# A change to a kernel

A Trainium2 kernel in Tile for eight cores. Each change is traced through the code before it is run; then its result is given, and at the end why.

## The inputs

From the reference program:

~~~python
kernel_name = 'mk_perceiver_d1_seqx_r2_db2112'
~~~

The reference program's inputs, by name, type and shape, before any split over the cores:

~~~text
x: bfloat16 [8, 128, 512]
ctx_1024: bfloat16 [8, 2048, 512]
L0_xattn_Wq: bfloat16 [512, 16, 64]
L0_xattn_bq: bfloat16 [16, 64]
L0_xattn_Wk: bfloat16 [512, 16, 64]
L0_xattn_bk: bfloat16 [16, 64]
L0_xattn_Wv: bfloat16 [512, 16, 64]
L0_xattn_bv: bfloat16 [16, 64]
L0_xattn_Wo: bfloat16 [16, 64, 512]
L0_xattn_bo: bfloat16 [512]
L0_attn_Wq: bfloat16 [512, 512]
L0_attn_bq: bfloat16 [512]
L0_attn_Wk: bfloat16 [512, 512]
L0_attn_bk: bfloat16 [512]
L0_attn_Wv: bfloat16 [512, 512]
L0_attn_bv: bfloat16 [512]
L0_attn_Wo: bfloat16 [512, 512]
L0_attn_bo: bfloat16 [512]
L0_ffn_wg: bfloat16 [512, 8]
L0_ffn_W1: bfloat16 [8, 512, 2048]
L0_ffn_b1: bfloat16 [8, 2048]
L0_ffn_W2: bfloat16 [8, 2048, 512]
L0_ffn_b2: bfloat16 [8, 512]
~~~

## The kernel

This version passes the check below.

~~~python
import numpy as np
import concourse.bass as bass
from concourse import mybir
BF = mybir.dt.bfloat16
F32 = mybir.dt.float32
AF = mybir.ActivationFunctionType
ALU = mybir.AluOpType
AX = mybir.AxisListType
CORES = ("core_a", "core_b", "hbm")
P = 128
D = 512
S = 2048
F = 2048
E = 8
CAP = 161
CW = 81
CT = ((0, 81), (81, 80))
N_SINK = 20
def input_shard_spec():
    return {
        "x": (CORES, None, None),
        "ctx_1024": (CORES, None, None),
        "L0_ffn_W1": (CORES, None, None),
        "L0_ffn_b1": (CORES, None),
        "L0_ffn_W2": (CORES, None, None),
        "L0_ffn_b2": (CORES, None),
    }
def kernel(tc, ins, outs):
    nc = tc.nc
    out = outs[0]
    x_d = ins["x"]
    ctx_d = ins["ctx_1024"]
    pid_table = nc.inline_tensor(
        np.repeat(np.arange(8, dtype=np.float32)[:, None], P, axis=1), name="pid_table"
    )
    with (
        tc.sbuf_pool(name="const", bufs=1) as cst,
        tc.sbuf_pool(name="wts", bufs=1) as wts,
        tc.sbuf_pool(name="small", bufs=1) as sm,
    ):
        ident = cst.tile([P, P], BF, name="ident")
        nc.gpsimd.memset(ident[:], 1.0)
        nc.gpsimd.affine_select(ident[:], ident[:], [[-1, P]], ALU.is_equal, 0.0, base=0, channel_multiplier=1)
        ones = cst.tile([P, P], BF, name="ones")
        nc.vector.memset(ones[:], 1.0)
        warm = cst.tile([P, 512], BF, name="warm")
        nc.gpsimd.memset(warm[:], 1.0)
        tri = cst.tile([P, P], BF, name="tri")
        nc.gpsimd.affine_select(tri[:], ones[:], [[1, P]], ALU.is_ge, 0.0, base=0, channel_multiplier=-1)
        neghalf = cst.tile([P, 1], F32, name="neghalf")
        nc.vector.memset(neghalf[:], -0.5)
        selp = cst.tile([P, 4, P], BF, name="selp")
        nrm = cst.tile([P, 2, P], BF, name="nrm")
        iota8 = cst.tile([P, 8], BF, name="iota8")
        iotac = cst.tile([P, CAP], BF, name="iotac")
        cidx = cst.tile([P, 16], F32, name="cidx")
        identf = cst.tile([P, P], F32, name="identf")
        def late_constants():
            nc.gpsimd.memset(selp[:], 1.0)
            nc.gpsimd.affine_select(selp[:], selp[:], [[-1, 4], [0, P]], ALU.is_equal, 0.0, base=0, channel_multiplier=1)
            nc.gpsimd.memset(nrm[:], 0.0)
            nc.gpsimd.iota(iota8[:], [[1, 8]], base=0, channel_multiplier=0, allow_small_or_imprecise_dtypes=True)
            nc.gpsimd.iota(iotac[:], [[1, CAP]], base=1, channel_multiplier=0, allow_small_or_imprecise_dtypes=True)
            nc.gpsimd.iota(cidx[:], [[CAP, 8], [CW, 2]], base=1, channel_multiplier=1, allow_small_or_imprecise_dtypes=True)
            nc.gpsimd.tensor_copy(identf[:], ident[:])
        bg_pool = tc.sbuf_pool(name="big", bufs=1)
        with bg_pool as bg:
            ctxT = [bg.tile([P, 4, 512], BF, name="ctxT%d" % c) for c in range(4)]
            wk = bg.tile([P, 4, 1024], BF, name="wk")
            wv = bg.tile([P, 4, 1024], BF, name="wv")
            wq = bg.tile([P, 4, 1024], BF, name="wq")
            xt = cst.tile([P, D], BF, name="xt")
            rows = cst.tile([40, P], BF, name="rows")
            brow = cst.tile([1, 5, D], BF, name="brow")
            pidc = cst.tile([P, 1], F32, name="pidc")
            def cload(c, r0_, r1):
                nc.sync.dma_start_transpose(ctxT[c][:, :, r0_:r1], ctx_d[0, c * 512 + r0_:c * 512 + r1, :])
            def wload(eng, t, nm, c0, c1):
                eng.dma_start(t[:, :, c0:c1],
                              ins[nm].rearrange("(c p) h k -> p c (h k)", p=P)[:, :, c0:c1])
            rowk = cst.tile([8, P], BF, name="rowk")
            cload(0, 0, 256)
            cload(0, 256, 512)
            wload(nc.sync, wv, "L0_xattn_Wv", 0, 256)
            for c in range(1, 4):
                cload(c, 0, 512)
            nc.scalar.dma_start(rowk[:], ins["L0_xattn_bk"][:, :].flatten().rearrange("(b p) -> b p", p=P))
            wload(nc.scalar, wk, "L0_xattn_Wk", 0, 256)
            nc.scalar.dma_start(xt[:], x_d[0])
            for i, nm in enumerate(("L0_xattn_bo", "L0_attn_bv", "L0_attn_bo", "L0_attn_bq", "L0_attn_bk")):
                nc.scalar.dma_start(brow[:, i, :], ins[nm][:].rearrange("(a d) -> a d", a=1))
            r0 = 0
            bias_at = {}
            for key, src, n in (("bq", ins["L0_xattn_bq"][:, :].flatten(), 8), ("bv", ins["L0_xattn_bv"][:, :].flatten(), 8),
                                ("b1", ins["L0_ffn_b1"][0], 16), ("b2", ins["L0_ffn_b2"][0], 4), ("bo2", ins["L0_attn_bo"][:], 4)):
                nc.gpsimd.dma_start(rows[r0:r0 + n, :], src.rearrange("(b p) -> b p", p=P))
                bias_at[key] = r0
                r0 += n
            NB = r0
            wload(nc.sync, wq, "L0_xattn_Wq", 0, 512)
            for c0, c1 in ((256, 512), (512, 1024)):
                wload(nc.sync, wk, "L0_xattn_Wk", c0, c1)
                wload(nc.sync, wv, "L0_xattn_Wv", c0, c1)
            wload(nc.sync, wq, "L0_xattn_Wq", 512, 1024)
            wo = wts.tile([P, 8, D], BF, name="wo")
            nc.sync.dma_start(wo[:], ins["L0_xattn_Wo"][:, :, :].rearrange("(b two) k d -> (two k) b d", two=2))
            aw = {}
            for nm in ("Wq", "Wk", "Wv", "Wo"):
                aw[nm] = wts.tile([P, 4, D], BF, name="aw" + nm)
                nc.sync.dma_start(aw[nm][:], ins["L0_attn_" + nm].rearrange("(c p) d -> p c d", p=P))
            wg = wts.tile([P, 4, E], BF, name="wg")
            nc.sync.dma_start(wg[:], ins["L0_ffn_wg"].rearrange("(c p) e -> p c e", p=P))
            wact = cst.tile([P, 1], F32, name="wact")
            nc.scalar.activation(wact[:], ones[:, 0:1], AF.Exp)
            pid = nc.gpsimd.partition_id()
            nc.gpsimd.dma_start(pidc[:], pid_table[bass.ds(pid, 1), :].rearrange("a p -> p a"))
            late_constants()
            lt8 = cst.tile([P, 8], BF, name="lt8")
            nc.gpsimd.tensor_scalar(lt8[:], iota8[:], pidc[:], None, ALU.is_lt)
            x1 = sm.tile([P, D], F32, name="x1")
            xn2 = sm.tile([P, D], BF, name="xn2")
            V = bg.tile([P, 16, 16, 65], BF, name="V")
            nc.gpsimd.memset(V[:, :, :, 64:65], 1.0)
            qT = bg.tile([P, 8, P], BF, name="qT")
            sums = sm.tile([P, 16], F32, name="sums")
            def ln_stats(xin, nm):
                st = sm.tile([P, 6], F32, name="st" + nm)
                mv = sm.tile([P, 2], F32, name="mv" + nm)
                rs = sm.tile([P, 2], F32, name="rs" + nm)
                nc.vector.bn_stats(st[:], xin)
                nc.vector.bn_aggr(mv[:], st[:])
                nc.vector.tensor_scalar(rs[:, 0:1], mv[:, 1:2], 1e-5, None, ALU.add)
                nc.gpsimd.tensor_tensor(rs[:, 1:2], rs[:, 0:1], neghalf[:], ALU.pow)
                return mv, rs
            def ln_apply(xin, xn_out, mv, rs):
                for h0 in (0, D // 2):
                    nc.vector.tensor_scalar(xn_out[:, h0:h0 + D // 2], xin[:, h0:h0 + D // 2], mv[:, 0:1], rs[:, 1:2],
                                            ALU.subtract, ALU.mult)
            def layernorm(xin, xn_out, nm):
                mv, rs = ln_stats(xin, nm)
                ln_apply(xin, xn_out, mv, rs)
                return rs
            with (
                tc.psum_pool(name="ps1", bufs=2) as ps,
                tc.sbuf_pool(name="kts", bufs=3) as kp,
                tc.sbuf_pool(name="pts", bufs=2) as pp,
            ):
                bcol = cst.tile([P, 64], F32, name="bcol")
                bcolk = cst.tile([P, 8], F32, name="bcolk")
                bo4 = cst.tile([P, 4, P], BF, name="bo4")
                wg2 = cst.tile([P, 4, 2 * E], BF, name="wg2")
                wog2 = cst.tile([P, 4, 2 * E], BF, name="wog2")
                def bias(nm, j):
                    o = bias_at[nm] + j
                    return bcol[:, o:o + 1]
                xn = bg.tile([P, D], BF, name="xn")
                xnT = bg.tile([P, 4, P], BF, name="xnT")
                KT, PT, AO, AT = {}, {}, {}, {}
                def kproj_mm(hp, sc, parts=((0, 512),)):
                    kps = ps.tile([P, 512], F32, tag="mm", name="kps")
                    for a0, a1 in parts:
                        for k in range(4):
                            nc.tensor.matmul(kps[:, a0:a1], wk[:, k, hp * P:(hp + 1) * P], ctxT[sc][:, k, a0:a1],
                                             start=(k == 0), stop=(k == 3))
                    return kps
                def kproj_out(hp, sc, kps):
                    if sc == 0:
                        KT[hp] = kp.tile([P, S], BF, name="kt")
                    nc.vector.tensor_scalar(KT[hp][:, sc * 512:(sc + 1) * 512], kps[:], bcolk[:, hp:hp + 1], None, ALU.add)
                def kproj(hp, sc):
                    kproj_out(hp, sc, kproj_mm(hp, sc))
                def vproj(hp, sc, eng="v"):
                    pv_ = ps.tile([P, 4, P], F32, tag="mm", name="pv")
                    for j in range(4):
                        sb = sc * 4 + j
                        for k in range(4):
                            nc.tensor.matmul(pv_[:, j, :], ctxT[sc][:, k, j * P:(j + 1) * P], wv[:, k, hp * P:(hp + 1) * P],
                                             start=(k == 0), stop=(k == 3))
                    dst = V[:, sc * 4:(sc + 1) * 4, 2 * hp:2 * hp + 2, 0:64]
                    src = pv_[:].rearrange("p j (h d) -> p j h d", d=64)
                    if eng == "v":
                        nc.vector.tensor_copy(dst, src)
                    else:
                        nc.scalar.copy(dst, src)
                def qproj(g, tag):
                    qp = ps.tile([P, 4, P], F32, tag=tag, name="qp", bufs=1)
                    for i in range(4):
                        hp = g * 4 + i
                        for k in range(4):
                            nc.tensor.matmul(qp[:, i, :], wq[:, k, hp * P:(hp + 1) * P], xnT[:, k, :],
                                             start=(k == 0), stop=(k == 3))
                    o = bias_at["bq"] + g * 4
                    nc.vector.tensor_tensor(qT[:, g * 4:(g + 1) * 4, :], qp[:],
                                            bcol[:, o:o + 4].rearrange("p (b a) -> p b a", a=1).to_broadcast([P, 4, P]),
                                            ALU.add)
                def scores(hp, sgs):
                    if sgs[0] == 0:
                        PT[hp] = pp.tile([P, 2, 16, P], BF, name="pt")
                    for sg in sgs:
                        sp = ps.tile([P, 2, 512], F32, tag="st", name="sp")
                        for j in range(4):
                            sb = sg * 4 + j
                            for h in range(2):
                                nc.tensor.matmul(sp[:, h, j * P:(j + 1) * P],
                                                 KT[hp][h * 64:(h + 1) * 64, sb * P:(sb + 1) * P],
                                                 qT[h * 64:(h + 1) * 64, hp, :], start=True, stop=True)
                        nc.scalar.activation(PT[hp][:, :, sg * 4:(sg + 1) * 4, :],
                                             sp[:].rearrange("p h (j q) -> p h j q", q=P), AF.Exp, scale=0.125)
                def pv(hp, by_group=False):
                    op = ps.tile([P, 2, 65], F32, tag="o", name="op", bufs=1)
                    if by_group:
                        seq = [(h, sb) for sg in range(4) for h in range(2) for sb in range(sg * 4, sg * 4 + 4)]
                    else:
                        seq = [(h, sb) for h in range(2) for sb in range(16)]
                    for h, sb in seq:
                        nc.tensor.matmul(op[:, h, :], PT[hp][:, h, sb, :], V[:, sb, 2 * hp + h, :],
                                         start=(sb == 0 and (h == 0 or not by_group)), stop=(sb == 15),
                                         skip_group_check=by_group)
                    nc.vector.tensor_copy(sums[:, 2 * hp:2 * hp + 2], op[:, :, 64])
                    rec = sm.tile([P, 2], F32, name="rec", bufs=2)
                    nc.vector.reciprocal(rec[:], op[:, :, 64])
                    AO[hp] = sm.tile([P, 2, 64], BF, name="ao", bufs=2)
                    nc.vector.tensor_tensor(AO[hp][:], op[:, :, 0:64],
                                            rec[:].rearrange("p (h a) -> p h a", a=1).to_broadcast([P, 2, 64]), ALU.mult)
                def attn_t(hp):
                    tp = ps.tile([P, P], BF, tag="o", name="tpa", bufs=1)
                    nc.tensor.transpose(tp[:], AO[hp][:].rearrange("p h d -> p (h d)"), ident[:])
                    AT[hp] = sm.tile([P, P], BF, name="at", bufs=2)
                    nc.vector.tensor_scalar(AT[hp][:], tp[:], bias("bv", hp), None, ALU.add)
                def wo_acc(xo, hp):
                    nc.tensor.matmul(xo[:], AT[hp][:], wo[:, hp, :], start=False, stop=(hp == 7))
                def xo_begin(full=True):
                    xo = ps.tile([P, D], F32, tag="xo", name="xo", bufs=1)
                    nc.tensor.matmul(xo[:], ident[:], xt[:], start=True, stop=False)
                    if full:
                        nc.tensor.matmul(xo[:], ones[0:1, :], brow[:, 0, :], start=False, stop=False)
                    return xo
                layernorm(xt, xn, "a")
                with tc.manual_schedule(engines={mybir.EngineType.PE}):
                    wu = ps.tile([P, 512], F32, tag="xo", name="wu", bufs=1)
                    for i in range(34):
                        nc.tensor.matmul(wu[:, 0:P], ones[:], ones[:], start=True, stop=True)
                    bps = ps.tile([P, 64], BF, tag="o", name="bps", bufs=1)
                    kps = kproj_mm(0, 0, ((0, 256), (256, 512)))
                    nc.tensor.transpose(bps[:, 0:8], rowk[:], ident[0:8, 0:8])
                    nc.vector.tensor_copy(bcolk[:], bps[:, 0:8])
                    kproj_out(0, 0, kps)
                    for c in range(4):
                        if c == 0:
                            kproj(1, 0)
                        else:
                            kproj(0, c)
                        vproj(0, c, "s")
                        if 0 < c < 3:
                            kproj(1, c)
                        if c == 1:
                            tp = ps.tile([P, 4, P], BF, tag="o", name="tpx", bufs=1)
                            for k in range(4):
                                nc.tensor.transpose(tp[:, k, :], xn[:, k * P:(k + 1) * P], ident[:])
                            nc.vector.tensor_copy(xnT[:], tp[:])
                            bps = ps.tile([P, 64], BF, tag="xo", name="bps2", bufs=1)
                            nc.tensor.transpose(bps[:, 0:NB], rows[:], ident[0:NB, 0:NB])
                            nc.vector.tensor_copy(bcol[:, 0:NB], bps[:, 0:NB])
                            o = bias_at["bo2"]
                            nc.gpsimd.tensor_copy(bo4[:], bcol[:, o:o + 4].rearrange("p (b a) -> p b a", a=1).to_broadcast([P, 4, P]))
                    qproj(0, "o")
                    kproj(1, 3)
                    xo = xo_begin()
                    for hp in range(8):
                        ks = [(kproj, hp + 2, sc) for sc in range(4)] if hp + 2 < 8 else []
                        vs_ = [(vproj, hp, sc) for sc in range(4)] if hp >= 1 else []
                        if not ks:
                            ks, vs_ = vs_[:2], vs_[2:]
                        scores(hp, (0, 1))
                        for i, (f, p_, sc) in enumerate(ks):
                            f(p_, sc)
                            if i == 0 and hp >= 2:
                                attn_t(hp - 2)
                        if hp >= 2:
                            wo_acc(xo, hp - 2)
                        if hp == 7:
                            pv(6)
                        scores(hp, (2, 3))
                        if hp == 0:
                            qproj(1, "o")
                        if hp == 3:
                            gm = ps.tile([P, E], F32, tag="o", name="gm", bufs=1)
                            for k in range(4):
                                nc.tensor.matmul(gm[:], ones[:], wg[:, k, :], start=(k == 0), stop=(k == 3))
                            gms = sm.tile([P, E], F32, name="gms")
                            nc.scalar.mul(gms[:], gm[:], 1.0 / D)
                            wgc = sm.tile([P, 4, E], F32, name="wgc")
                            nc.gpsimd.tensor_tensor(wgc[:], wg[:], gms[:].rearrange("p (a e) -> p a e", a=1).to_broadcast([P, 4, E]),
                                                    ALU.subtract)
                            nc.gpsimd.tensor_copy(wg2[:, :, 0:E], wgc[:])
                            nc.gpsimd.tensor_tensor(wg2[:, :, E:2 * E], wgc[:], wg2[:, :, 0:E], ALU.subtract)
                        for i, (f, p_, sc) in enumerate(vs_):
                            f(p_, sc)
                            if i == 0 and hp == 7:
                                attn_t(6)
                        if 1 <= hp < 7:
                            pv(hp - 1)
                    wo_acc(xo, 6)
                    pv(7, by_group=True)
                    ok = sm.tile([P, 16], F32, name="ok")
                    ok2 = sm.tile([P, 16], F32, name="ok2")
                    cnt = sm.tile([P, 1], F32, name="cnt")
                    cntb = sm.tile([P, 1], BF, name="cntb")
                    nc.vector.tensor_scalar(ok[:], sums[:], 1e-20, None, ALU.is_ge)
                    nc.vector.scalar_tensor_tensor(ok2[:], sums[:], 1e30, ok[:], ALU.is_le, ALU.mult, accum_out=cnt[:])
                    nc.vector.tensor_copy(cntb[:], cnt[:])
                    awoT = sm.tile([P, 4, 4, P], BF, name="awoT")
                    def wo_t(j):
                        tp = ps.tile([P, 4, P], BF, tag="mm", name="tpw")
                        for c in range(4):
                            nc.tensor.transpose(tp[:, c, :], aw["Wo"][:, c, j * P:(j + 1) * P], ident[:])
                        nc.scalar.copy(awoT[:, j], tp[:])
                    def spin(n, w=P):
                        wu = ps.tile([P, 2, 512], F32, tag="st", name="wu")
                        for i in range(n):
                            nc.tensor.matmul(wu[:, 0, 0:w], ones[:], warm[:, 0:w], start=True, stop=True)
                    wo_t(0)
                    wo_t(1)
                    spin(2)
                    attn_t(7)
                    cps = ps.tile([1, 1], F32, tag="o", name="cps", bufs=1)
                    spin(5)
                    wo_acc(xo, 7)
                    nc.tensor.matmul(cps[:], cntb[:], ones[:, 0:1], start=True, stop=True)
                    cint = sm.tile([1, 1], mybir.dt.int32, name="cint")
                    wo_t(2)
                    wo_t(3)
                    mv2, rs2 = ln_stats(xo, "b")
                    nc.scalar.copy(x1[:], xo[:])
                    nc.vector.tensor_copy(cint[:], cps[:])
                    spin(12)
                    wogp = ps.tile([P, 4, 2 * E], F32, tag="mm", name="wogp")
                    for c in range(4):
                        for j in range(4):
                            nc.tensor.matmul(wogp[:, c, :], awoT[:, j, c, :], wg2[:, j, :], start=(j == 0), stop=(j == 3))
                    wogs = sm.tile([P, 4, 2 * E], F32, name="wogs")
                    nc.scalar.copy(wogs[:], wogp[:])
                good = nc.values_load(cint[:], min_val=0, max_val=2048)
                with tc.If(good != 2048, preferred_fallthrough_block=False):
                    x1b = xo_begin(False)
                    qz = [sm.tile([P, P], BF, name="qz%d" % h) for h in range(2)]
                    for h in range(2):
                        nc.vector.memset(qz[h][:], 0.0)
                    with tc.For_i(0, 8, 1) as hp:
                        kt = kp.tile([P, S], BF, name="kt")
                        for sc in range(4):
                            kps = ps.tile([P, 512], F32, tag="mm", name="kps")
                            for k in range(4):
                                nc.tensor.matmul(kps[:], wk[:, k, bass.ds(hp * P, P)], ctxT[sc][:, k, :],
                                                 start=(k == 0), stop=(k == 3))
                            nc.vector.tensor_scalar(kt[:, sc * 512:(sc + 1) * 512], kps[:],
                                                    bcolk[:, bass.ds(hp, 1)], None, ALU.add)
                        op = ps.tile([P, 2, 65], F32, tag="o", name="op", bufs=1)
                        for h in range(2):
                            r = slice(h * 64, (h + 1) * 64)
                            nc.vector.tensor_copy(qz[h][r, :], qT[r, bass.ds(hp, 1), :].rearrange("p a q -> p (a q)"))
                            sps = []
                            mxs = sm.tile([P, 2], F32, name="mxs", bufs=2)
                            for half in range(2):
                                sp = ps.tile([P, 2, 512], F32, tag="st", name="sp")
                                for j in range(2):
                                    c0 = (half * 2 + j) * 512
                                    nc.tensor.matmul(sp[:, j, :], qz[h][:], kt[:, c0:c0 + 512], start=True, stop=True)
                                nc.vector.tensor_reduce(mxs[:, half:half + 1], sp[:], AX.XY, ALU.max)
                                sps.append(sp)
                            nm_ = sm.tile([P, 1], F32, name="nm", bufs=2)
                            nc.vector.tensor_tensor(nm_[:], mxs[:, 0:1], mxs[:, 1:2], ALU.max)
                            nc.vector.tensor_scalar(nm_[:], nm_[:], -0.125, None, ALU.mult)
                            pn = kp.tile([P, S], BF, name="pn", bufs=1)
                            for half in range(2):
                                nc.scalar.activation(pn[:, half * 1024:(half + 1) * 1024],
                                                     sps[half][:].rearrange("p a b -> p (a b)"), AF.Exp, bias=nm_[:], scale=0.125)
                            pt = pp.tile([P, 16, P], BF, name="ptf")
                            for g in range(4):
                                tp = ps.tile([P, 4, P], BF, tag="mm", name="tpf")
                                for j in range(4):
                                    sb = g * 4 + j
                                    nc.tensor.transpose(tp[:, j, :], pn[:, sb * P:(sb + 1) * P], ident[:])
                                nc.vector.tensor_copy(pt[:, g * 4:(g + 1) * 4, :], tp[:])
                            for sb in range(16):
                                nc.tensor.matmul(op[:, h, :], pt[:, sb, :],
                                                 V[:, sb, bass.ds(hp * 2 + h, 1), :].rearrange("p a d -> p (a d)"),
                                                 start=(sb == 0), stop=(sb == 15))
                        rec = sm.tile([P, 2], F32, name="recf")
                        nc.vector.reciprocal(rec[:], op[:, :, 64])
                        aof = sm.tile([P, 2, 64], BF, name="aof")
                        nc.vector.tensor_tensor(aof[:], op[:, :, 0:64],
                                                rec[:].rearrange("p (h a) -> p h a", a=1).to_broadcast([P, 2, 64]), ALU.mult)
                        tp = ps.tile([P, P], BF, tag="mm", name="tpg")
                        nc.tensor.transpose(tp[:], aof[:].rearrange("p h d -> p (h d)"), ident[:])
                        atf = sm.tile([P, P], BF, name="atf")
                        nc.vector.tensor_scalar(atf[:], tp[:], bcol[:, bass.ds(hp + bias_at["bv"], 1)], None, ALU.add)
                        nc.tensor.matmul(x1b[:], atf[:], wo[:, bass.ds(hp, 1), :].rearrange("p a d -> p (a d)"),
                                         start=False, stop=False, skip_group_check=True)
                    nc.tensor.matmul(x1b[:], ones[0:1, :], brow[:, 0, :], start=False, stop=True, skip_group_check=True)
                    nc.vector.tensor_copy(x1[:], x1b[:])
                    st2 = sm.tile([P, 6], F32, name="st2")
                    nc.vector.bn_stats(st2[:], x1[:])
                    nc.vector.bn_aggr(mv2[:], st2[:])
                    nc.vector.tensor_scalar(rs2[:, 0:1], mv2[:, 1:2], 1e-5, None, ALU.add)
                    nc.gpsimd.tensor_tensor(rs2[:, 1:2], rs2[:, 0:1], neghalf[:], ALU.pow)
                ln_apply(x1, xn2, mv2, rs2)
                wogf = sm.tile([P, 4, E], F32, name="wogf")
                nc.gpsimd.tensor_tensor(wogf[:], wogs[:, :, 0:E], wogs[:, :, E:2 * E], ALU.add)
                nc.gpsimd.tensor_copy(wog2[:, :, 0:E], wogf[:])
                nc.gpsimd.tensor_tensor(wog2[:, :, E:2 * E], wogf[:], wog2[:, :, 0:E], ALU.subtract)
        with (
            tc.sbuf_pool(name="ffw", bufs=1) as fw,
            tc.sbuf_pool(name="sa", bufs=1) as sa,
        ):
            w1 = fw.tile([P, 4, F], BF, name="w1")
            w2 = fw.tile([P, 16, D], BF, name="w2")
            nc.sync.dma_start(w1[:], ins["L0_ffn_W1"][0].rearrange("(c p) f -> p c f", p=P))
            nc.sync.dma_start(w2[:], ins["L0_ffn_W2"][0].rearrange("(c p) d -> p c d", p=P))
            x2 = sm.tile([P, D], F32, name="x2")
            x1h = sa.tile([P, D], BF, name="x1h")
            x1l = sa.tile([P, D], BF, name="x1l")
            nc.gpsimd.tensor_copy(x1h[:], x1[:])
            nc.gpsimd.tensor_tensor(x1l[:], x1[:], x1h[:], ALU.subtract)
            with tc.psum_pool(name="ps2", bufs=1) as ps, tc.manual_schedule(engines={mybir.EngineType.PE}):
                def bank(tag, shape, dt=F32):
                    return ps.tile(shape, dt, tag=tag, name=tag)
                pq = [bank("q", [P, 2, P]), bank("t1", [P, 2, P])]
                pk = [bank("ka", [P, 2, P]), bank("kb", [P, 2, P])]
                for b in range(4):
                    nc.tensor.matmul(pq[b // 2][:, b % 2, :], brow[:, 3, b * P:(b + 1) * P], ones[0:1, :], start=(b % 2 == 0), stop=False,
                                     skip_group_check=True)
                    nc.tensor.matmul(pk[b // 2][:, b % 2, :], brow[:, 4, b * P:(b + 1) * P], ones[0:1, :],
                                     start=(b % 2 == 0), stop=False, skip_group_check=True)
                xnT2 = sa.tile([P, 4, P], BF, name="xnT2")
                tp = bank("tp", [P, 4, P], BF)
                for k in range(4):
                    nc.tensor.transpose(tp[:, k, :], xn2[:, k * P:(k + 1) * P], ident[:])
                nc.vector.tensor_copy(xnT2[:], tp[:])
                sq = sa.tile([P, 4, P], BF, name="sq")
                sk = sa.tile([P, 4, P], BF, name="sk")
                lg = [bank("g0", [P, 4, P]), bank("g1", [P, 4, P])]
                for half in range(2):
                    for dst, w in ((pq, "Wq"), (pk, "Wk")):
                        for i in range(2):
                            b = half * 2 + i
                            for k in range(4):
                                nc.tensor.matmul(dst[half][:, i, :], aw[w][:, k, b * P:(b + 1) * P], xnT2[:, k, :],
                                                 start=False, stop=(k == 3), skip_group_check=True)
                        if w == "Wq":
                            nc.vector.tensor_scalar(sq[:, half * 2:half * 2 + 2, :], dst[half][:], 0.125, None, ALU.mult)
                        else:
                            nc.scalar.copy(sk[:, half * 2:half * 2 + 2, :], dst[half][:])
                for b in range(4):
                    for h in range(2):
                        nc.tensor.matmul(lg[h][:, b, :], sq[h * 64:(h + 1) * 64, b, :], sk[h * 64:(h + 1) * 64, b, :],
                                         start=True, stop=True)
                lt = [bank("t0", [P, 4, P]), bank("t1", [P, 4, P])]
                for b in range(4):
                    for h in range(2):
                        nc.tensor.matmul(lt[h][:, b, :], sk[h * 64:(h + 1) * 64, b, :], sq[h * 64:(h + 1) * 64, b, :],
                                         start=(b == 0), stop=False, skip_group_check=True)
                for h in range(2):
                    nc.vector.tensor_reduce(nrm[:, h, 0:4], lg[h][:], AX.X, ALU.max, negate=True)
                vp = bank("ka", [P, D])
                nc.tensor.matmul(vp[:], ones[0:1, :], brow[:, 1, :], start=True, stop=False)
                nc.tensor.matmul(vp[:], xnT2[:, 0, :], aw["Wv"][:, 0, :], start=False, stop=False)
                sv = sa.tile([P, 4, 2, 64], F32, name="sv")
                A_T = sa.tile([P, 2, 4, P], BF, name="A_T")
                A_ = sa.tile([P, 2, 4, P], BF, name="A_")
                cm = [sa.tile([P, 4], F32, name="cm%d" % h) for h in range(2)]
                for h in range(2):
                    rps = bank("tp" if h == 0 else "q", [P, P], BF)
                    nc.tensor.transpose(rps[:], nrm[:, h, :], ident[:])
                    rT = sa.tile([P, P], BF, name="rT%d" % h)
                    nc.scalar.copy(rT[:], rps[:])
                    for b in range(4):
                        nc.tensor.matmul(lt[h][:, b, :], selp[:, b, :], rT[:], start=False, stop=True, skip_group_check=True)
                    nc.vector.tensor_reduce(cm[h][:], lt[h][:], AX.X, ALU.max, negate=True)
                    for b in range(4):
                        nc.scalar.activation(A_T[:, h, b, :], lt[h][:, b, :], AF.Exp, bias=cm[h][:, b:b + 1])
                for k in range(1, 4):
                    nc.tensor.matmul(vp[:], xnT2[:, k, :], aw["Wv"][:, k, :], start=False, stop=(k == 3))
                nc.scalar.copy(sv[:], vp[:].rearrange("p (b h d) -> p b h d", h=2, d=64))
                for h in range(2):
                    tp = bank("g%d" % h, [P, 4, P], BF)
                    for b in range(4):
                        nc.tensor.transpose(tp[:, b, :], A_T[:, h, b, :], ident[:])
                    nc.vector.tensor_copy(A_[:, h], tp[:])
                UV = ("q", "ka", "kb", "tp")
                def half_step(M, vec, it, nm, dt):
                    t = sa.tile([P, 2, 4], dt, name=nm, bufs=2 if dt == BF else 1)
                    for g in range(4):
                        h, b0 = g // 2, 2 * (g % 2)
                        pu = bank(UV[g], [P, 2])
                        for i in range(2):
                            rhs = ones[:, 0:1] if vec is None else vec[:, h, b0 + i:b0 + i + 1]
                            nc.tensor.matmul(pu[:, i:i + 1], M[:, h, b0 + i, :], rhs, start=True, stop=True)
                        with nc.allow_low_precision("sinkhorn scale"):
                            nc.vector.reciprocal(t[:, h, b0:b0 + 2], pu[:])
                    return t
                v = None
                so = None
                gp = None
                xTs = []
                for it in range(N_SINK):
                    last = it == N_SINK - 1
                    u = half_step(A_T, v, it, "u", BF)
                    v = half_step(A_, u, it, "vf" if last else "v", F32 if last else BF)
                    if it == 5:
                        so = bank("g1", [P, D])
                        nc.tensor.matmul(so[:], ones[0:1, :], brow[:, 2, :], start=True, stop=False)
                    if it in (6, 7):
                        nc.tensor.matmul(so[:], ident[:], (x1h, x1l)[it - 6][:], start=False, stop=False)
                    if it in (8, 10):
                        xT = sa.tile([P, 4, P], BF, name="xT%d" % it)
                        tp = bank("g0", [P, 4, P], BF)
                        for k in range(4):
                            nc.tensor.transpose(tp[:, k, :], (x1h, x1l)[(it - 8) // 2][:, k * P:(k + 1) * P], ident[:])
                        nc.scalar.copy(xT[:], tp[:])
                        xTs.append(xT)
                    if it == 12:
                        gp = bank("g0", [P, 2 * E])
                        for k in range(4):
                            nc.tensor.matmul(gp[:], bo4[:, k, :], wg2[:, k, :], start=(k == 0), stop=False)
                    if it in (13, 14):
                        for k in range(4):
                            nc.tensor.matmul(gp[:], xTs[it - 13][:, k, :], wg2[:, k, :], start=False, stop=False)
                vs = sa.tile([P, 4, 2, 64], BF, name="vs")
                at2 = sa.tile([P, 4, 2, 64], BF, name="at2")
                ao = [bank("t0", [P, 4, 64]), bank("t1", [P, 4, 64])]
                def scaled(dst, src, w, h):
                    nc.vector.tensor_tensor(dst, src, w[:, h, :].rearrange("p (b a) -> p b a", a=1).to_broadcast([P, 4, 64]), ALU.mult)
                for h in range(2):
                    scaled(vs[:, :, h, :], sv[:, :, h, :], v, h)
                    for b in range(4):
                        nc.tensor.matmul(ao[h][:, b, :], A_T[:, h, b, :], vs[:, b, h, :], start=True, stop=True)
                for h in range(2):
                    scaled(at2[:, :, h, :], ao[h][:], u, h)
                aT2 = sa.tile([P, 4, P], BF, name="aT2")
                for half in range(2):
                    tp = bank("ka" if half == 0 else "q", [P, 2, P], BF)
                    for i in range(2):
                        nc.tensor.transpose(tp[:, i, :], at2[:, half * 2 + i].rearrange("p h d -> p (h d)"), ident[:])
                    if half == 0:
                        nc.vector.tensor_copy(aT2[:, 0:2, :], tp[:])
                    else:
                        nc.scalar.copy(aT2[:, 2:4, :], tp[:])
                for k in range(4):
                    nc.tensor.matmul(gp[:], aT2[:, k, :], wog2[:, k, :], start=False, stop=(k == 3))
                for k in range(4):
                    nc.tensor.matmul(so[:], aT2[:, k, :], aw["Wo"][:, k, :], start=False, stop=(k == 3))
                gl = sa.tile([P, E], F32, name="gl")
                nc.vector.tensor_reduce(gl[:], gp[:].rearrange("p (a e) -> p e a", a=2), AX.X, ALU.add)
                mx = sa.tile([P, 8], F32, name="mx")
                nc.vector.max(mx[:], gl[:])
                mi = sa.tile([P, 8], mybir.dt.uint32, name="mi")
                nc.vector.max_index(mi[:], mx[:], gl[:])
                top = sa.tile([P, 2], BF, name="top")
                nc.vector.tensor_copy(top[:], mi[:, 0:2])
                topf = sa.tile([P, 1], F32, name="topf")
                nc.vector.tensor_copy(topf[:], top[:, 0:1])
                ownoh = sa.tile([P, E], BF, name="ownoh")
                nc.vector.tensor_scalar(ownoh[:], iota8[:], topf[:], None, ALU.is_equal)
                wu = bank("kb", [P, 512])
                for i in range(3):
                    nc.tensor.matmul(wu[:], ones[:], warm[:], start=True, stop=True)
                mv3, rs3 = ln_stats(so, "c")
                nc.scalar.copy(x2[:], so[:])
            ENG = mybir.EngineType
            with tc.psum_pool(name="ps3", bufs=1) as ps, tc.manual_schedule(engines={ENG.PE, ENG.DVE, ENG.Activation}):
                def spin3(n, tag="w3"):
                    wu = ps.tile([P, 512], F32, tag=tag, name="wu3")
                    for i in range(n):
                        nc.tensor.matmul(wu[:], ones[:], warm[:], start=True, stop=True)
                xfh = [sa.tile([P, 256], BF, name="xfh%d" % c) for c in range(2)]
                for c in range(2):
                    nc.vector.tensor_scalar(xfh[c][:], x2[:, c * 256:(c + 1) * 256], mv3[:, 0:1], rs3[:, 1:2],
                                            ALU.subtract, ALU.mult)
                allx = [sa.tile([P, 8, 256], BF, name="allx%d" % c) for c in range(2)]
                alltop = sa.tile([P, 8, 2], BF, name="alltop")
                with tc.collective(replica_groups=[list(range(8))], shared_outs=[allx[0][:], allx[1][:], alltop[:]], sems=3) as cc:
                    i2 = cc.remote_dma_broadcast_einops(alltop[:], top[:], remote_sem=cc.sems[2], repeat="R p f -> S p R f")
                    for c in range(2):
                        i1 = cc.remote_dma_broadcast_einops(allx[c][:], xfh[c][:], remote_sem=cc.sems[c], repeat="R p f -> S p R f")
                    cc.wait_inc(cc.sems[2], i2, acquire=[alltop[:]])
                    spin3(4)
                    me = sa.tile([P, 8], BF, name="me")
                    nc.vector.tensor_scalar(me[:], alltop[:, :, 0], pidc[:], None, ALU.is_equal)
                    rk = ps.tile([P, 8], F32, tag="w1", name="rk")
                    nc.tensor.matmul(rk[:], tri[:], me[:], start=True, stop=True)
                    for s_ in range(1, 8):
                        nc.tensor.matmul(rk[:, s_:8], ones[:], me[:, 0:8 - s_], start=False, stop=True, skip_group_check=True)
                    oh = sa.tile([P, 8, E], BF, name="oh")
                    nc.vector.tensor_tensor(oh[:], alltop[:, :, 0:1].to_broadcast([P, 8, E]),
                                            iota8[:].rearrange("p (a e) -> p a e", a=1).to_broadcast([P, 8, E]), ALU.is_equal)
                    slot = sa.tile([P, 8], F32, name="slot")
                    nc.vector.tensor_tensor(slot[:], rk[:], me[:], ALU.mult)
                    prev = sa.tile([P, 8, E], BF, name="prev")
                    nc.vector.tensor_tensor(prev[:], oh[:], lt8[:].rearrange("p (r a) -> p r a", a=1).to_broadcast([P, 8, E]), ALU.mult)
                    prs = sa.tile([P, E], BF, name="prs")
                    with nc.allow_low_precision("exact small counts"):
                        nc.vector.tensor_reduce(prs[:], prev[:].rearrange("p r e -> p e r"), AX.X, ALU.add)
                    rk2 = ps.tile([P, E], F32, tag="w0", name="rk2")
                    nc.tensor.matmul(rk2[:], tri[:], ownoh[:], start=True, stop=False)
                    nc.tensor.matmul(rk2[:], ones[:], prs[:], start=False, stop=True)
                    Sm = [sa.tile([P, CAP], BF, name="Sm%d" % r) for r in range(8)]
                    for r in range(8):
                        nc.vector.tensor_scalar(Sm[r][:], iotac[:], slot[:, r:r + 1], None, ALU.is_equal)
                    rsel = sa.tile([P, E], F32, name="rsel")
                    rank = sa.tile([P, 1], F32, name="rank")
                    nc.vector.tensor_tensor(rsel[:], rk2[:], ownoh[:], ALU.mult)
                    nc.vector.tensor_reduce(rank[:], rsel[:], AX.X, ALU.add)
                    okc = sa.tile([P, 1], F32, name="okc")
                    nc.vector.tensor_scalar(okc[:], rank[:], float(CAP), None, ALU.is_le)
                    loc = sa.tile([P, 1], F32, name="loc")
                    nc.vector.scalar_tensor_tensor(loc[:], topf[:], float(CAP), rank[:], ALU.mult, ALU.add)
                    nc.vector.tensor_tensor(loc[:], loc[:], okc[:], ALU.mult)
                    locr = sa.tile([P, P], F32, name="locr")
                    nc.vector.tensor_scalar(locr[:], ones[:], loc[:], None, ALU.mult)
                    nmx = sa.tile([P, 1], F32, name="nmx")
                    nc.vector.tensor_scalar(nmx[:], mx[:, 0:1], rs3[:, 1:2], -1.0, ALU.mult, ALU.mult)
                    ex = sa.tile([P, E], F32, name="ex")
                    se = sa.tile([P, 1], F32, name="se")
                    nc.scalar.activation(ex[:], gl[:], AF.Exp, bias=nmx[:], scale=rs3[:, 1:2], accum_out=se[:])
                    nc.scalar.activation(wact[:], ones[:, 0:1], AF.Gelu)
                    cw = sa.tile([P, 1], F32, name="cw")
                    nc.vector.reciprocal(cw[:], se[:])
                    spin3(3)
                    xeT = sa.tile([P, 4, CAP], BF, name="xeT")
                    xp = [ps.tile([P, CAP], F32, tag="x%d" % k, name="xp") for k in range(4)]
                    for c in range(2):
                        cc.wait_inc(cc.sems[c], i1, acquire=[allx[c][:]])
                        for r in range(8):
                            for k in range(2):
                                nc.tensor.matmul(xp[2 * c + k][:], allx[c][:, r, k * P:(k + 1) * P], Sm[r][:],
                                                 start=(r == 0), stop=(r == 7))
                        nc.vector.tensor_copy(xeT[:, 2 * c, :], xp[2 * c][:])
                        nc.scalar.copy(xeT[:, 2 * c + 1, :], xp[2 * c + 1][:])
                lb = ps.tile([P, P], F32, tag="x1", name="lb")
                nc.tensor.matmul(lb[:], locr[:], identf[:], start=True, stop=True)
                locb = sa.tile([P, P], F32, name="locb")
                nc.vector.tensor_copy(locb[:], lb[:])
                SoT = sa.tile([CW, 16, P], BF, name="SoT")
                for i in range(16):
                    nc.vector.tensor_scalar(SoT[:, i, :], locb[0:CW, :], cidx[0:CW, i:i + 1], None, ALU.is_equal)
                hT = sa.tile([P, 16, CAP], BF, name="hT")
                for f in range(16):
                    hp_ = ps.tile([P, CAP], F32, tag="w%d" % (f % 4), name="hp_")
                    for k in range(4):
                        nc.tensor.matmul(hp_[:], w1[:, k, f * P:(f + 1) * P], xeT[:, k, :], start=(k == 0), stop=(k == 3))
                    nc.scalar.activation(hT[:, f, :], hp_[:], AF.Gelu, bias=bias("b1", f))
                x3 = [sa.tile([P, 256], BF, name="x3%d" % c) for c in range(2)]
                ysb = [sa.tile([CW, 2, P], BF, name="ysb%d" % k) for k in range(4)]
                ally = [sa.tile([CW, 8, 2, P], BF, name="ally%d" % k) for k in range(4)]
                allo = [sa.tile([P, 8, 256], BF, name="allo%d" % c) for c in range(2)]
                for k in range(4):
                    nc.gpsimd.memset(ysb[k][:], 0.0)
                yT = sa.tile([P, 4, CAP], BF, name="yT")
                def y_mm(yp, k, f0, f1):
                    for f in range(f0, f1):
                        nc.tensor.matmul(yp[:], w2[:, f, k * P:(k + 1) * P], hT[:, f, :], start=(f == 0), stop=(f == 15))
                def y_t(k):
                    tpy = ps.tile([CW, 2, P], BF, tag="w%d" % (k % 4), name="tpy")
                    for ct, (c0, cn) in enumerate(CT):
                        nc.tensor.transpose(tpy[0:cn, ct, :], yT[:, k, c0:c0 + cn], ident[:])
                    for ct, (c0, cn) in enumerate(CT):
                        nc.vector.tensor_copy(ysb[k][0:cn, ct, :], tpy[0:cn, ct, :])
                def combine(fo, k, i0, i1):
                    c0 = (k % 2) * P
                    for i in range(i0, i1):
                        cn = CT[i % 2][1]
                        nc.tensor.matmul(fo[:, c0:c0 + P], SoT[0:cn, i, :], ally[k][0:cn, i // 2, i % 2, :],
                                         start=(i == 0 and k % 2 == 0), stop=(i == 15), skip_group_check=True)
                with tc.collective(replica_groups=[list(range(8))], shared_outs=[t[:] for t in ally + allo], sems=6) as cc:
                    def send(k):
                        return cc.remote_dma_broadcast_einops(ally[k][:], ysb[k][:], remote_sem=cc.sems[k], repeat="R p c f -> S p R c f")
                    for k in range(4):
                        yp = ps.tile([P, CAP], F32, tag="x%d" % (2 + k % 2), name="yp")
                        y_mm(yp, k, 0, 7)
                        if k >= 1:
                            y_t(k - 1)
                            i1 = send(k - 1)
                        y_mm(yp, k, 7, 16)
                        nc.vector.tensor_scalar(yT[:, k, :], yp[:], bias("b2", k), None, ALU.add)
                    fo = [ps.tile([P, 256], F32, tag="x%d" % c, name="fo") for c in range(2)]
                    cc.wait_inc(cc.sems[0], i1, acquire=[ally[0][:]])
                    combine(fo[0], 0, 0, 8)
                    y_t(3)
                    send(3)
                    combine(fo[0], 0, 8, 16)
                    for k in range(1, 4):
                        cc.wait_inc(cc.sems[k], i1, acquire=[ally[k][:]])
                        combine(fo[k // 2], k, 0, 16)
                        if k % 2:
                            c = k // 2
                            nc.vector.scalar_tensor_tensor(x3[c][:], fo[c][:], cw[:], x2[:, c * 256:(c + 1) * 256],
                                                           ALU.mult, ALU.add)
                            i2 = cc.remote_dma_broadcast_einops(allo[c][:], x3[c][:], remote_sem=cc.sems[4 + c],
                                                                repeat="R p f -> S p R f")
                    for c in range(2):
                        cc.wait_inc(cc.sems[4 + c], i2, acquire=[allo[c][:]])
                        nc.sync.dma_start(out.rearrange("r p f -> p r f")[:, :, c * 256:(c + 1) * 256], allo[c][:])
~~~

## The check

Each version is built for the chip and then run in the instruction-level simulator with its race detector on. The run must end, and the outputs must be finite and agree with the reference within bounds. A version can fail by a data race, a semaphore race, a deadlock, NaN or inf, wrong values, a read of memory that it has not written, or a refusal by the build. The simulator fills memory that was never written with NaN and refuses most reads of bytes that still belong to an earlier tile. Tile gives a tile its slot at its first write; tiles of one tag take their slots in the order in which the code first writes them, while other ready work may be reordered; a deadlock over slots is found when the kernel is built.

## Change 1, to the kernel above

~~~diff
--- before.py
+++ after.py
@@ -1,6 +1,8 @@
 import numpy as np
 import concourse.bass as bass
 from concourse import mybir
+from concourse.libnrt import ArmIdentity
+from concourse.replica_groups import get_dma_mask_from_physical, logical_to_physical_core_id
 BF = mybir.dt.bfloat16
 F32 = mybir.dt.float32
 AF = mybir.ActivationFunctionType
@@ -579,6 +581,12 @@
                                             ALU.subtract, ALU.mult)
                 allx = [sa.tile([P, 8, 256], BF, name="allx%d" % c) for c in range(2)]
                 alltop = sa.tile([P, 8, 2], BF, name="alltop")
+                nmx = sa.tile([P, 1], F32, name="nmx")
+                nc.vector.tensor_scalar(nmx[:], mx[:, 0:1], rs3[:, 1:2], -1.0, ALU.mult, ALU.mult)
+                ex = sa.tile([P, E], F32, name="ex")
+                se = sa.tile([P, 1], F32, name="se")
+                nc.scalar.activation(ex[:], gl[:], AF.Exp, bias=nmx[:], scale=rs3[:, 1:2], accum_out=se[:])
+                nc.scalar.activation(wact[:], ones[:, 0:1], AF.Gelu)
                 with tc.collective(replica_groups=[list(range(8))], shared_outs=[allx[0][:], allx[1][:], alltop[:]], sems=3) as cc:
                     i2 = cc.remote_dma_broadcast_einops(alltop[:], top[:], remote_sem=cc.sems[2], repeat="R p f -> S p R f")
                     for c in range(2):
@@ -618,12 +626,6 @@
                     nc.vector.tensor_tensor(loc[:], loc[:], okc[:], ALU.mult)
                     locr = sa.tile([P, P], F32, name="locr")
                     nc.vector.tensor_scalar(locr[:], ones[:], loc[:], None, ALU.mult)
-                    nmx = sa.tile([P, 1], F32, name="nmx")
-                    nc.vector.tensor_scalar(nmx[:], mx[:, 0:1], rs3[:, 1:2], -1.0, ALU.mult, ALU.mult)
-                    ex = sa.tile([P, E], F32, name="ex")
-                    se = sa.tile([P, 1], F32, name="se")
-                    nc.scalar.activation(ex[:], gl[:], AF.Exp, bias=nmx[:], scale=rs3[:, 1:2], accum_out=se[:])
-                    nc.scalar.activation(wact[:], ones[:, 0:1], AF.Gelu)
                     cw = sa.tile([P, 1], F32, name="cw")
                     nc.vector.reciprocal(cw[:], se[:])
                     spin3(3)
@@ -677,11 +679,11 @@
                         return cc.remote_dma_broadcast_einops(ally[k][:], ysb[k][:], remote_sem=cc.sems[k], repeat="R p c f -> S p R c f")
                     for k in range(4):
                         yp = ps.tile([P, CAP], F32, tag="x%d" % (2 + k % 2), name="yp")
-                        y_mm(yp, k, 0, 7)
+                        y_mm(yp, k, 0, 9)
                         if k >= 1:
                             y_t(k - 1)
                             i1 = send(k - 1)
-                        y_mm(yp, k, 7, 16)
+                        y_mm(yp, k, 9, 16)
                         nc.vector.tensor_scalar(yT[:, k, :], yp[:], bias("b2", k), None, ALU.add)
                     fo = [ps.tile([P, 256], F32, tag="x%d" % c, name="fo") for c in range(2)]
                     cc.wait_inc(cc.sems[0], i1, acquire=[ally[0][:]])
@@ -696,8 +698,15 @@
                             c = k // 2
                             nc.vector.scalar_tensor_tensor(x3[c][:], fo[c][:], cw[:], x2[:, c * 256:(c + 1) * 256],
                                                            ALU.mult, ALU.add)
-                            i2 = cc.remote_dma_broadcast_einops(allo[c][:], x3[c][:], remote_sem=cc.sems[4 + c],
-                                                                repeat="R p f -> S p R f")
-                    for c in range(2):
-                        cc.wait_inc(cc.sems[4 + c], i2, acquire=[allo[c][:]])
-                        nc.sync.dma_start(out.rearrange("r p f -> p r f")[:, :, c * 256:(c + 1) * 256], allo[c][:])
+                    for arm in tc.SwitchCoreId([ENG.Pool, ENG.SP], n=512):
+                        rank = arm.logical % 8
+                        phys = [logical_to_physical_core_id(arm.logical - rank + r, arm.node_id_4) for r in range(8)]
+                        masks = [get_dma_mask_from_physical(p, phys[0]) for p in phys]
+                        to = ArmIdentity(arm.node_id_4 * 128 + phys[0], n=512).pa
+                        for c in range(2):
+                            cc.remote_dma(allo[c][:, rank, :], x3[c][:], remote_sem=cc.sems[4 + c],
+                                          pid=to.pnc, routing_id=to.rid, dma_engine_mask=masks[rank])
+                        if rank == 0:
+                            for c in range(2):
+                                cc.wait_inc(cc.sems[4 + c], sum(bin(m).count("1") for m in masks), acquire=[allo[c][:]])
+                                nc.sync.dma_start(out.rearrange("r p f -> p r f")[:, :, c * 256:(c + 1) * 256], allo[c][:])
~~~

### Trace

1. The hunks, in order.
   - Imports: `ArmIdentity`, `get_dma_mask_from_physical` and `logical_to_physical_core_id`.
   - `nmx`, `ex`, `se` and both activations move from late in the first collective to just before it opens. They touch `mx`, `rs3`, `gl`, `wact` and no PSUM.
   - The split of `y_mm` goes from 7 to 9, touching PSUM tags x2 and x3 only.
   - The last two broadcasts and the eight-way output store become `cc.remote_dma` calls in the arms of `tc.SwitchCoreId`. Only `rank == 0` waits and stores. They touch `x3`, `allo`, `cc.sems[4]`, `cc.sems[5]` and `out`.

2. Moved block: does every operand have a writer before the new place? `mx` is written by `nc.vector.max(mx[:], gl[:])`, and `gl` by the reduce over `gp`, both in the ps2 block. `rs3` comes from `mv3, rs3 = ln_stats(so, "c")`, whose column 1 is a GpSimd `pow`. The `xfh` operations directly above already read `rs3[:, 1:2]` as a pointer scalar. `wact` and `ones` date from the start. All are SBUF tiles in pools still open, so no name is read before its write.

3. Order on the manually scheduled engines. DVE now runs xfh[0], xfh[1], nmx, then `me`. ACT runs Exp, Gelu, then the `xeT` copies. Exp waits for `nmx`, and `nmx` waits only for earlier DVE and GpSimd work, so no wait points at a remote arrival.
   - `nmx[:]` is a [P,1] operand read by ACT, and `se` is read later by `nc.vector.reciprocal(cw[:], se[:])`. Those are cross-engine dependencies that Tile orders.
   - The two pointer scalars of `xfh` share F32. `nmx` has one pointer scalar and one immediate.
   - Table order is Exp, then Gelu. The copies after it need no switch, since the Trainium skill's ScalarE page says cheap functions such as copy appear in every set.
   - No tile grows: the same five tiles exist, allocated earlier in `sa`.

4. Is the accumulation in `yp` still one group? For k=0, f runs 0..8 then 9..15, with start at f=0 and stop at f=15. For k=1 the same happens in tag x3, with `y_t(0)` between. That call transposes into tag w0, a different tile and so a different bank under Tile, so its `first_mm` does not clear the bits of `yp`. For k=3, `y_t(2)` uses w2 and `yp` uses x3.
   - The reads of `yT[:, k-1]` by `y_t(k-1)` follow the DVE write at the end of the previous trip. Only time moves.
   - `i1` is still bound at k=1..3, and the later waits use the value from `send(2)`, as before.

5. Remote sends: are `x3` bytes written before they leave? `x3[0]` is written by DVE at k=1 and `x3[1]` at k=3, both before the switch in program order. The sends are Pool work in an arm over Pool and SP, and Tile makes them wait for the DVE producer. Nothing writes `x3` afterwards.

6. Destinations: rank r writes `allo[c][:, r, :]` on phys[0], with shape [P, 256] against `x3[c]` [P, 256]. For rank 0 this is row 0, for rank 4 row 4, for rank 7 row 7. The eight rows of 256 columns are disjoint and cover `allo[c]` [P, 8, 256]. Two senders never share a byte. Rank 0 also sends to itself, so no row is left unwritten there.

7. Counts. Rank r passes `masks[rank]`, with `masks = [get_dma_mask_from_physical(p, phys[0]) for p in phys]`. Rank 0 waits for the sum of the set bits over all eight masks. If a remote DMA posts one increment per engine of its mask, the target is exactly the full total, met only when every sender's last engine has posted.
   - The Trainium skill's DMA page warns that an intermediate semaphore value does not tell which bytes have landed. A wait for the total of all increments is not an intermediate value, and sems 4 and 5 each carry one column half only.
   - How `remote_dma` counts with a mask is not in the printed lines.
   - On ranks 1 to 7 nothing increments and nothing waits on sems 4 and 5, so no wait hangs there.

8. Could a sender write before rank 0 is ready? `allo` is still in `shared_outs=[t[:] for t in ally + allo]`, so the collective's entry covers it as before. Nothing else in the kernel uses those bytes.

9. Cyclic wait on rank 0: its two sends are issued before its two waits in the arm. Senders on ranks 1 to 7 wait for their own `x3`, and that depends on the `ally` waits, which every rank still feeds through `send(k)` before the switch. No cycle forms. The name `rank` shadows the earlier tile, and that tile's last reader, `loc`, has already been traced. `ENG` is defined above the ps3 block.

10. Arms as traced code: arms for n=512 repeat the same calls, and every eighth acquires `allo` before the next arm names it as a destination. Whether the builder treats arms as exclusive, which a switch implies, is not printed. The engines named in the list, Pool and SP, are neither PE, DVE nor Activation, so the manual schedule is not split by instructions inside the arms.

11. Output: before, every core stored all eight rows, columns 0..255 and 256..511. Now only rank 0 does, again with all rows and both halves. Ranks 1 to 7 leave their `out` unwritten. If the check reads each core's `out`, NaN would appear there; if it reads one full copy from the first core, everything is present. The file has an `input_shard_spec` and no output one, and `out` has the full eight-row shape, so a single complete copy can be the result. Which copies are compared is not in the printed lines.

12. Weighing. The moved block and the split are sound. The destination rows, semaphore totals and source order of the gather agree on the page. The riskiest access is the read of `allo[c]` by the final store on rank 0, closed by `cc.wait_inc(cc.sems[4 + c], sum(bin(m).count("1") for m in masks), acquire=[allo[c][:]])`. The open risk is the unwritten `out` on ranks 1 to 7, which would show as NaN. The forecast is a pass, with that doubt kept large.

Verdict before the run: it passes the check (chance of passing: 57 in 100).

### Result

The version passed the check.

## Why change 1 passed

A near version read memory that it had not written, or went out of bounds:

~~~text
concourse.bass_interp.WorkerFailure: Worker process crashed during simulation: 2 (exit code 1), 4 (exit code 1), 5 (exit code 1), 6 (exit code 1), 8 (exit code 1)
Worker 2 raised RuntimeError: Attempt to read data for sbuf tensor allo0_3229 (id: 230) accessed memory that's potentially conflicting with
- pt_1409 (line 200, id: 82)
(The other workers' errors are in this exception's `raised`, and on stderr.)
~~~

From that version to this one:

~~~diff
--- before.py
+++ after.py
@@ -699,5 +699,5 @@
                             nc.vector.scalar_tensor_tensor(x3[c][:], fo[c][:], cw[:], x2[:, c * 256:(c + 1) * 256],
                                                            ALU.mult, ALU.add)
-                    for arm in tc.SwitchCoreId([ENG.Pool], n=512):
+                    for arm in tc.SwitchCoreId([ENG.Pool, ENG.SP], n=512):
                         rank = arm.logical % 8
                         phys = [logical_to_physical_core_id(arm.logical - rank + r, arm.node_id_4) for r in range(8)]
@@ -710,4 +710,3 @@
                             for c in range(2):
                                 cc.wait_inc(cc.sems[4 + c], sum(bin(m).count("1") for m in masks), acquire=[allo[c][:]])
-                for c in range(2):
-                    nc.sync.dma_start(out.rearrange("r p f -> p r f")[:, :, c * 256:(c + 1) * 256], allo[c][:])
+                                nc.sync.dma_start(out.rearrange("r p f -> p r f")[:, :, c * 256:(c + 1) * 256], allo[c][:])
~~~

The easiest place to break is the final read of `allo[c]`. Every arm pushes `x3[c]` to `phys[0]` only, so `allo` is filled on one core of the eight, in rows `allo[c][:, rank, :]` for ranks 0 to 7. The store must therefore run on that core alone, and it does, because `nc.sync.dma_start(out.rearrange(...)...)` stands under `if rank == 0:`. There `acquire=[allo[c][:]]` makes the store wait for the summed mask bits; by the settled facts the `wait_inc` line itself executes nothing.

In the near version the same store stood after the switch, so all eight cores ran it. By the settled facts the join pads the other arms up to the largest count, so their stores were released although nothing had arrived. The message fits: worker 2 read `allo0_3229` over bytes that conflict with `pt_1409`, an earlier tile in that space. Workers 4, 5, 6 and 8 are listed too, five of the eight in all; the message shows neither which worker is rank 0 nor why at least two of the seven non-receiving cores are not listed. Adding `ENG.SP` likely serves the store, which now issues from SP inside the arm.

The rule, that memory never written or still another tile's may not be read (for most reads), comes from the check and the message. Behaviour on a chip is not run.

The trace in hindsight. The forecast was right. Steps 6, 7 and 12 decided it: rows complete on rank 0, totals equal, store behind the count. Step 11 saw that only rank 0 stores, but weighed only the missing `out`, not the bad read of `allo` elsewhere that the guard prevents.

Step 3 is false in "the same five tiles exist": the block moves three, `nmx`, `ex` and `se`. Step 7 is false in "nothing increments and nothing waits on sems 4 and 5" for ranks 1 to 7: the join pads those arms and the kernel's end waits for announced counts, so no hang for another reason. Step 8 is false in "Nothing else in the kernel uses those bytes": the message shows `allo0_3229` lying over bytes of `pt_1409`, a tile of the earlier attention block.

Step 7's mask count, step 10's exclusive arms and step 11's compared copies rested on unseen code. The pass shows the unwritten `out` copies do not fail this check.

To carry over. When a broadcast to all cores becomes a gather to one, check that every read of the gathered buffer stands in the receiving core's arm, since a read after the join runs on cores whose copy was never written.
